# A change to a kernel

A Trainium2 kernel in raw Bass. Each change is traced through the code before it is run; then its result is given, and at the end why.

## The inputs

From the reference program:

~~~python
kernel_name = 'mk_xattn_ffn_d2_seqx_r4_ea1f86'
~~~

The reference program's inputs, by name, type and shape:

~~~text
x: float32 [16, 256, 512]
ctx_2048: float32 [16, 256, 512]
L0_xattn_theta_w: float32 [128, 256]
L0_xattn_theta_b: float32 [128]
L0_xattn_phi_w: float32 [128, 256]
L0_xattn_phi_b: float32 [128]
L0_xattn_g_w: float32 [128, 256]
L0_xattn_g_b: float32 [128]
L0_xattn_ln_gamma: float32 [128, 512]
L0_xattn_ln_beta: float32 [128, 512]
L0_xattn_out_w: float32 [256, 128]
L0_xattn_out_b: float32 [256]
L0_ffn_W_base: float32 [512, 512]
L0_ffn_b_base: float32 [512]
L0_ffn_W_router: float32 [8, 512]
L0_ffn_A_w: float32 [8, 8, 512]
L0_ffn_B_w: float32 [8, 512, 8]
L1_xattn_gamma: float32 []
L1_ffn_router_weight: float32 [512, 64]
L1_ffn_gate_proj: float32 [64, 512, 192]
L1_ffn_up_proj: float32 [64, 512, 192]
L1_ffn_down_proj: float32 [64, 192, 512]
~~~

## The kernel

This version passes the check below. Parts that the changes do not touch are left out, as marked.

~~~python
from contextlib import ExitStack
import numpy as np
import concourse.bass as bass
from concourse import mybir
ALU = mybir.AluOpType
ACT = mybir.ActivationFunctionType
X = mybir.AxisListType.X
F32 = mybir.dt.float32
F32R = mybir.dt.float32r
BF16 = mybir.dt.bfloat16
I32 = mybir.dt.int32
U32 = mybir.dt.uint32
P = 128
EPS = 1e-5
class Waits:
    def __init__(self, engine):
        self.engine, self.reached = engine, {}
    def wait_ge(self, sem, n):
        if self.reached.get(id(sem), 0) < n:
            self.engine.wait_ge(sem, n)
            self.reached[id(sem)] = n
class Count:
    def __init__(self):
        self.n = 0
    def up(self, by=1):
        self.n += by
        return self.n
PREPARE = 64
TENSOR = {"theta": 6, "phi": 6.25, "g": 11.75, "s0": 7, "t0": 13, "lat0": 14.75, "s1": 8.25, "t1": 13.25,
          "lat1": 19.75, "s2": 10.5, "t2": 14.25, "lat2": 20.25, "s3": 11, "t3": 15, "lat3": 21, "mean": 24.25,
          "o0": 28.25, "o1": 28.25, "x0": 33, "b00": 35.25, "b01": 36.25, "b02": 36.5, "b03": 37, "f0": 37.5,
          "x1": 34.25, "b10": 36.5, "b11": 37, "b12": 37.25, "b13": 37.5, "f1": 37.5, "lora": 36, "gated": 37}
SCALAR = {"xn0": 5.75, "xn1": 6, "xn20": 31.25, "xn21": 32.25, "xn40": 38.5, "xn41": 38.75, "theta": 6.25, "phi": 6.5,
          "g": 12, "s0": 9.75, "n0": 10.25, "t0": 13.25, "s1": 10.5, "n1": 11.75, "t1": 13.5, "s2": 11, "n2": 12.25,
          "t2": 14.5, "s3": 11.75, "n3": 12.5, "t3": 16.5, "lat": 21.25, "relu": 28, "k_hi0": 15.5, "k_hi1": 19,
          "x0": 33.5, "x1": 34.5, "gate_exp": 36.5, "gated": 37.25, "q_hi0": 38.75, "q_hi1": 38.75}
VECTOR = {"stats0": 3.75, "stats1": 5.25, "s0": 8.5, "r0": 10, "s1": 10.25, "r1": 11.25, "s2": 10.75, "r2": 12,
          "s3": 11.25, "r3": 12.25, "moments": 22, "mean": 24.5, "scale0": 26.25, "scale1": 26.25, "k_lo0": 32.25,
          "k_lo1": 34, "o0": 28.5, "on0": 28.5, "o1": 28.5, "on1": 28.5, "b0": 37.75, "bn0": 37.75, "b1": 37.75,
          "bn1": 37.75, "lora": 36.25, "lora2": 36.25, "gates0": 36.75, "gates1": 36.75, "q_lo0": 39, "q_lo1": 39.75}
GPSIMD = {"rstd": 5.5, "res0": 9.25, "res1": 10.25, "lat_rstd": 25, "rstd2": 28.75, "rstd4": 38}
SYNC = {"ctx": -11.75, "x": -5.5, "v": 36.75, "k0": 36.25, "k1": 37.5, "k2": 38.5, "k3": 40.5, "q0": 40.5, "q1": 40.5,
        "q2": 40.75, "q3": 41.25}
TENSOR_OUT = {"x0": 38, "x1": 40, "route": 42, "place": 44}
SCALAR_OUT = {"x0": 38.25, "x1": 40.25, "exp": 42.5}
VECTOR_OUT = {"stats0": 10.25, "stats1": 12.75, "rows0": 16.5, "rows1": 17.75, "peak": 42.25, "top0": 43.75,
              "top1": 43.75, "top2": 43.75, "place0": 44.5, "place1": 44.5, "place2": 46.5}
GPSIMD_OUT = {"rstd": 14.25, "send": 63}
SYNC_OUT = {"out": 10}
TENSOR_TAIL = {"sums0": -4, "sums2": -3.5, "sums1": 0.25}
SCALAR_TAIL = {"sums": 0.75, "expand": 2.75}
VECTOR_TAIL = {"inv": 4, "add": 5.5}
TENSOR_MAX = {"max": 1}
SCALAR_MAX = {"max": 1.25}
VECTOR_MAX = {"max_lo": 1.5}
SYNC_MAX = {"max": 1.75}
WEIGHTED = 6.75
LEAD = 5
FIRST_FILLS = 24
FILL_FROM, FILL_SLOTS = 46, 92
def schedule(dims, prepare, tail, maxima, dispatch, core):
    B, HALF, NHEAD, C = dims["B"], dims["HALF"], dims["NHEAD"], dims["T"] // P
    H4 = NHEAD // HALF
    QUAD, SLOTS = C * H4, NHEAD * C
    AHEAD = LEAD * H4
    out = []
    if "fill" in core:
        late = dims["NEXP"] - FIRST_FILLS
        out += [(prepare["k0"] - PREPARE, 0, ("fill", n)) for n in range(FIRST_FILLS)]
        out += [(FILL_FROM + n * FILL_SLOTS / late - PREPARE, 0, ("fill", FIRST_FILLS + n)) for n in range(late)]
    for n in range(B * SLOTS):
        if "key" in core:
            out.append((n, 0, ("key", n)))
        if "score" in core:
            out.append((n - AHEAD, 1, ("score", n)))
        if "add" in core and n // H4 % C == 1:
            out.append((n + 1, 2, ("add", n)))
        if "weighted" in core and n % H4 == 0:
            out.append((n + WEIGHTED, 2, ("pv", n // H4)))
    for quad in range(B * HALF):
        out += [(QUAD * (quad + 1) - AHEAD - 1 + o, 3, ("tail", quad, what)) for what, o in maxima.items()]
        out += [(QUAD * (quad + 1) + o, 3, ("tail", quad, what)) for what, o in tail.items()]
    for b in range(B):
        out += [(SLOTS * b - PREPARE + o, 4, ("prep", b, what)) for what, o in prepare.items()]
        for what, o in dispatch.items():
            for n in range(HALF * dims["TOPK"] if what == "send" else 1):
                out.append((SLOTS * (b + 1) + o + n, 5, ("disp", b, what, n)))
    return [(at, ev) for at, _, ev in sorted(out, key=lambda x: x[:2])]
def bank_stage(ev):
    if ev[0] not in ("prep", "tail", "disp"):
        return None
    what = ev[2]
    if ev[0] == "prep" and what in ("lat0", "lat1", "lat2", "lat3"):
        what = "lat"
    elif ev[0] == "prep" and what[0] in "bf" and what[:2] != "bn":
        what = "b" + what[1]
    elif ev[0] == "tail" and what[:4] == "sums":
# ... lines 98 to 100 left out
    elif ev[0] == "disp" and what in ("peak", "exp"):
        what = "route"
    elif ev[0] == "disp" and what == "place0":
        what = "place"
    return ev[0], what, ev[1]
def build(nc, a, out, out_odd, slots_dram, dims):
    B, HALF, T, L, NHEAD, DQ, NE, NEXP, CAP, TOPK, NRANK = (
        dims[k] for k in ("B", "HALF", "T", "L", "NHEAD", "DQ", "NE", "NEXP", "CAP", "TOPK", "NRANK"))
    C = T // P
    NR = NE * NRANK
    LB0, LB1 = NR, NR + 33
    ROWS = B * HALF * P
    INNER = dims["INNER"]
    IR = INNER - P
    ROW = T + 1 + NEXP
    NSLOT = NEXP * CAP
    SCALE = float(DQ) ** -0.5
    SK = 3 * DQ
    SKM = SK + 2
    HPH = NHEAD // HALF
    W1 = NE + NR
    H4 = NHEAD // HALF
    NX = 4
    NB = 5
    NW = 3
    NY = 4
    NI = 6
    ND = 3
    BC = NHEAD * C
    tensor_order = schedule(dims, TENSOR, TENSOR_TAIL, TENSOR_MAX, TENSOR_OUT, ("key", "score", "weighted"))
    scalar_order = schedule(dims, SCALAR, SCALAR_TAIL, SCALAR_MAX, SCALAR_OUT, ("key",))
    vector_order = schedule(dims, VECTOR, VECTOR_TAIL, VECTOR_MAX, VECTOR_OUT, ("score",))
    gpsimd_order = schedule(dims, GPSIMD, {}, {}, GPSIMD_OUT, ("add",))
    sync_order = schedule(dims, SYNC, {}, SYNC_MAX, SYNC_OUT, ("fill",))
    read_at = {}
    for at, ev in scalar_order + vector_order:
        stage = bank_stage(ev)
        read_at[stage] = max(at, read_at.get(stage, at))
    use, taken, read_last = {}, [0, 0, 0], [-2 * PREPARE] * 3
    for _, ev in tensor_order:
        stage = bank_stage(ev)
        if stage and stage not in use:
            i = min((read_last[i], taken[i], i) for i in range(3))[2]
            use[stage] = 5 + i, taken[i]
            taken[i] += 1
            read_last[i] = read_at[stage]
    stack = ExitStack()
    with stack:
        def sem(name):
            return stack.enter_context(nc.semaphore(name))
        def sb(name, shape, dt=F32, on=stack):
            return on.enter_context(nc.sbuf_tensor(name, shape, dt))
        psum = [stack.enter_context(nc.psum_tensor(f"bank{i}", [P, 512], F32)) for i in range(8)]
        full = [sem(f"bank_full{i}") for i in range(8)]
        free = [sem(f"bank_free{i}") for i in range(8)]
        first_in = sem("first_weights_in")
        weights_in = sem("weights_in")
        x_in = [sem(f"x_in{i}") for i in range(NX)]
        ctx_in = [sem(f"ctx_in{i}") for i in range(2)]
        v_in = [sem(f"v_in{i}") for i in range(2)]
        k_in = [[sem(f"k_in{i}_{hq}") for hq in range(HPH)] for i in range(2)]
        q_in = [[sem(f"q_in{i}_{hq}") for hq in range(HPH)] for i in range(2)]
        slots_filled = sem("slots_filled")
        out_in = [sem(f"out_in{i}") for i in range(NX)]
        sent = [sem(f"sent{i}") for i in range(2)]
        pool_ready = sem("pool_constants_ready")
        dve_ready = sem("dve_constants_ready")
        stack_ones = sem("stack_ones_ready")
        fill_ready = sem("fill_row_ready")
        dve_step = sem("dve_step")
        pool_step = sem("pool_step")
        x_moments = sem("x_moments")
        x_rstd_ok = sem("x_rstd_ok")
        row_moments = sem("row_moments")
        rstd2_ok = sem("rstd2_ok")
        rstd4_ok = sem("rstd4_ok")
        out_moments = sem("out_moments")
        out_rstd_ok = sem("out_rstd_ok")
        xn_ok = sem("xn_ok")
        xn2_ok = sem("xn2_ok")
        xn4_ok = sem("xn4_ok")
        residual_ok = sem("residual_ok")
        prob_ok = sem("prob_ok")
        neg_max_ok = sem("neg_max_ok")
        k_hi_ok = sem("k_hi_ok")
        q_hi_ok = sem("q_hi_ok")
        x3_ok = sem("x3_ok")
        pv_done = sem("pv_done")
        p_sum_ok = sem("p_sum_ok")
        pv_free = sem("pv_free")
        inv_ok = sem("inverse_sums_ok")
        max_in = sem("max_rows_in")
        norm_ok = sem("norm_ok")
        k_lo_ok = sem("k_lo_ok")
        q_lo_ok = sem("q_lo_ok")
        moments_ok = sem("moments_ok")
        lat_var = sem("lat_var")
        lat_rstd = sem("lat_rstd")
        lat_scaled = sem("lat_scaled")
        lat_relu = sem("lat_relu")
        lora_split = sem("lora_weights_split")
        gated_ones = sem("gated_ones_ready")
        gate_diff = sem("gate_diff")
        gate_exp = sem("gate_exp")
        gated_ok = sem("gated_ok")
        max_hi_ok = sem("max_hi_ok")
        lat_centred = sem("lat_centred")
        probs_ok = sem("probs_ok")
        top_ok = sem("top_ok")
        routed_ok = sem("routed_ok")
        p_sum_read = sem("p_sum_read")
        sums_mid = sem("sums_mid")
        rows_ok = sem("rows_ok")
        route_max = sem("route_max")
        mask_ok = sem("mask_ok")
        seen_ok = sem("seen_ok")
        slots_ok = sem("slots_ok")
        weights_of = [sem(f"expert_weights_in{i}") for i in range(NB)]
        down_of = [[sem(f"down_pair_in{i}_{k}") for k in range(2)] for i in range(ND)]
        rows_of = [sem(f"expert_rows_in{i}") for i in range(NB)]
        adds_issued = sem("adds_issued")
        merged = sem("odd_rows_merged")
        added = [[sem(f"added{i}_{q}") for q in range(2)] for i in range(2)]
        xt_hi_ok = sem("xt_hi_ok")
        gu_hi_ok = sem("gu_hi_ok")
        gu_lo_ok = sem("gu_lo_ok")
        dn_hi_ok = sem("dn_hi_ok")
        dn_lo_ok = sem("dn_lo_ok")
        row_ids_ok = sem("row_ids_ok")
        silu_ok = sem("silu_ok")
        ht_hi_ok = sem("ht_hi_ok")
        ht_lo_ok = sem("ht_lo_ok")
        small = ExitStack()
        stack.enter_context(small)
        ident = sb("ident", [P, P])
        ones = sb("ones", [P, P])
        rows = [sb(f"row{i}", [P, HALF, ROW]) for i in range(2)]
        slot_i = [sb(f"slot_i{i}", [P, HALF, TOPK], I32) for i in range(2)]
        def A(name, shape, dt=F32):
            return sb(name, shape, dt, small)
        below = A("below", [P, P], BF16)
        ones16 = A("ones16", [P, P], BF16)
        neg_half = A("neg_half", [P, 2])
        iota8 = A("iota8", [P, NE])
        expert_off = A("expert_off", [P, NEXP])
        row_no = A("row_no", [P, 2])
        theta_w = A("theta_w", [P, HALF, L])
        phi_w = A("phi_w", [P, HALF, L])
        g_w = A("g_w", [P, HALF, L])
        lat_b = A("lat_b", [P, 3])
        ln_gamma = A("ln_gamma", [P, T])
        ln_beta = A("ln_beta", [P, T])
        out_w = A("out_w", [P, HALF * P])
        out_b = A("out_b", [P, HALF])
        base_w = A("base_w", [P, C, T])
        lora_in = A("lora_in", [P, C, NE + NR])
        lora_hi = A("lora_hi", [2 * NR, T], F32R)
        lora_lo = A("lora_lo", [LB1, T], F32R)
        route_w = A("route_w", [P, C, NEXP])
        gamma1 = A("gamma1", [P, 1])
        fill_row = rows[1]
        x_buf = [A(f"x{i}", [P, HALF, T]) for i in range(NX)]
        ctx_buf = [A(f"ctx{i}", [P, HALF, T]) for i in range(2)]
        q_st = [A(f"q_stack{i}", [SKM, NHEAD, T], F32R) for i in range(2)]
        k_st = [A(f"k_stack{i}", [SKM, NHEAD, T], F32R) for i in range(2)]
        v_t = [A(f"v_t{i}", [P, C, NHEAD, DQ]) for i in range(2)]
        max_col = [A(f"max_col{i}", [P, H4, C]) for i in range(2)]
        max_hi = A("max_hi", [H4 * C, P], F32R)
        max_lo = A("max_lo", [H4 * C, P], F32R)
        xn = A("xn", [P, HALF, T])
        xn2 = A("xn2", [P, HALF, T])
        theta = A("theta", [P, T])
        phi = A("phi", [P, T])
        g_sb = A("g_sb", [P, T])
        prob = A("prob", [P, C, T])
# ... lines 276 to 326 left out
        small.close()
        gu = [sb(f"gate_up{i}", [P, C, 2 * INNER]) for i in range(NB)]
        dn = [sb(f"down{i}", [P, 2, T + T // 2]) for i in range(ND)]
        xe = [sb(f"x_slots{i}", [P, 2, ROW]) for i in range(NB)]
        gu_hi, gu_lo = ([sb(f"gate_up_{part}{i}", [P, C, 2 * INNER], F32R) for i in range(NW)] for part in ("hi", "lo"))
        dn_hi, dn_lo = ([sb(f"down_{part}{i}", [P, 2 * T], F32R) for i in range(ND)] for part in ("hi", "lo"))
        dn_mix = [sb(f"down_mixed{i}", [P, 2, T], F32R) for i in range(ND)]
        xt_hi, xt_lo = ([sb(f"x_slots_t_{part}{i}", [P, C, CAP], F32R) for i in range(2)] for part in ("hi", "lo"))
        act_g = [sb(f"silu{i}", [P, 2, CAP]) for i in range(2)]
        hid = [sb(f"hidden_t{i}", [P, 2, CAP]) for i in range(2)]
        ht_hi, ht_lo = ([sb(f"hidden_t_{part}{i}", [P, 2, CAP], F32R) for i in range(2)] for part in ("hi", "lo"))
        ye = [sb(f"y_slots{i}", [P, 2, T]) for i in range(NY)]
        issue_mark = sb("issue_mark", [P, 1])
        row_ids = [sb(f"row_ids{i}", [P, 2, 1], I32) for i in range(NI)]
        N_FIRST = 16 * (3 * HALF + 2)
        N_WEIGHTS = 16 * 11
        N_POOL = 4
        N_ZERO = (ROWS + CAP) // CAP
        N_MERGE = 4
        N_DVE = 1
        U = 2 * NEXP
        full_a = [BC * B // 2] * 4 + [0] + taken
        def sent_before(b):
            return 16 * HALF * TOPK * (b // 2)
        def halves(t):
            return [t[:, i, 0:T] for i in range(HALF)]
        def expert_slots(e_):
            return slots_dram[e_ * CAP:(e_ + 1) * CAP, :].rearrange("(c p) w -> p c w", p=P)
        block = stack.enter_context(nc.Block())
        @block.sync
        def _(e):
            w = Waits(e)
            def load_x(b):
                if b >= NX:
                    w.wait_ge(out_in[b % NX], 16 * (b // NX))
                    w.wait_ge(rows_ok, 2 * (b - NX + 1))
                e.dma_start(x_buf[b % NX][:, :, :], a["x"][b].rearrange("(h p) t -> p h t", p=P)).then_inc(
                    x_in[b % NX], 16)
            def load_ctx(b):
                if b >= 2:
                    bank, n = use["prep", "theta", b - 2]
                    w.wait_ge(full[bank], n + 1)
                    w.wait_ge(k_lo_ok, 2 * (b - 2) + 2)
                    w.wait_ge(residual_ok, 2 * (b - 2) + 2)
                e.dma_start(ctx_buf[b % 2][:, :, :], a["ctx"][b].rearrange("(h p) t -> p h t", p=P)).then_inc(
                    ctx_in[b % 2], 16)
            def load_v(b):
                if b >= 2:
                    w.wait_ge(pv_done, HALF * C * (b - 1))
                e.dma_start(v_t[b % 2][:, :, :, :].rearrange("p c h d -> p c (h d)"),
                            a["ctx_t"][b].rearrange("(c p) d -> p c d", p=P)).then_inc(v_in[b % 2], 16)
            def stack_rows(dst, parts, hq, done):
                for n, part in enumerate(parts):
                    e.dma_start(dst[n * DQ:(n + 1) * DQ, hq:NHEAD:HPH, :].bitcast(F32),
                                part[hq * DQ:(hq + 1) * DQ].bitcast(F32)).then_inc(done[hq], 16)
            def max_rows(quad):
                b, half = divmod(quad, HALF)
                bank, n = use["tail", "max", quad]
                w.wait_ge(free[bank], n + 1)
                heads = slice(half * H4, (half + 1) * H4)
                for row, part in ((SK, max_hi), (SK + 1, max_lo)):
                    dst = q_st[b % 2][row:row + 1, heads, :].rearrange("o h (c q) -> o (h c) q", q=P)
                    e.dma_start(dst.bitcast(F32), part[:, :].bitcast(F32)).then_inc(max_in, 16)
            def stacks_free(b):
                if b >= 2:
                    n = BC * (b - 1)
                    w.wait_ge(full[0], n // 2)
                    w.wait_ge(full[1], n // 2)
                    w.wait_ge(full[2], n // 2)
                    w.wait_ge(full[3], n // 2)
# ... lines 397 to 455 left out
            def load_weights(e_):
                i, k = e_ % NB, e_ // NB
                if k:
                    w.wait_ge(gu_lo_ok, 2 * (e_ - NB) + 2)
                e.dma_start(gu[i][:, :, :], a["gate_up"][e_]).then_inc(weights_of[i], 16)
                pair, odd = divmod(e_, 2)
                if pair >= ND:
                    w.wait_ge(dn_lo_ok, 2 * (pair - ND) + 2)
                e.dma_start(dn[pair % ND][:, odd, :], a["down"][e_]).then_inc(down_of[pair % ND][odd], 16)
            def load_rows(e_):
                i, k = e_ % NB, e_ // NB
                if k:
                    u = 2 * (e_ - NB) + 1
                    w.wait_ge(free[6 + u % 2], full_a[6 + u % 2] + u // 2 + 1)
                    w.wait_ge(row_ids_ok, e_ - NB + 1)
                e.dma_start(xe[i][:, :, :], expert_slots(e_)).then_inc(rows_of[i], 16)
            for e_ in range(3):
                load_weights(e_)
            for i in range(2):
                w.wait_ge(sent[i], sent_before(B))
            load_rows(0)
            load_rows(1)
# ... lines 478 to 492 left out
        def _(e):
            w = Waits(e)
            def take(bank, n):
                if n:
                    w.wait_ge(free[bank], n)
            def turn_of(*stage):
                bank, n = use[stage]
                take(bank, n)
                return psum[bank], full[bank]
            def read(what, b):
                w.wait_ge(free[use["prep", what, b][0]], use["prep", what, b][1] + 1)
            def prepare(b, what):
# ... lines 505 to 525 left out
                elif what in ("s0", "s1", "s2", "s3"):
# ... lines 527 to 529 left out
                    bank, done = turn_of("prep", what, b)
                    e.matmul(bank[:, :], theta[:, c * P:(c + 1) * P], phi[:, :], start=True, stop=True).then_inc(done, 1)
                elif what in ("t0", "t1", "t2", "t3"):
                    j = int(what[1])
                    w.wait_ge(prob_ok, C * (b + 1))
                    bank, done = turn_of("prep", what, b)
                    for c in range(C):
                        m = e.transpose(bank[:, c * P:(c + 1) * P], prob[:, c, j * P:(j + 1) * P], ident[:, :])
                    m.then_inc(done, 1)
                elif what in ("lat0", "lat1", "lat2", "lat3"):
# ... lines 540 to 546 left out
                elif what == "mean":
                    w.wait_ge(moments_ok, b + 1)
                    bank, done = turn_of("prep", what, b)
                    e.matmul(bank[:, 0:2], ones[:, :], lat_mv[:, 0:2], start=True, stop=False)
                    e.matmul(bank[:, 1:2], lat_mv[:, 0:1].to_broadcast([P, P]), lat_mv[:, 0:1], start=False,
                             stop=True).then_inc(done, 1)
                elif what in ("o0", "o1"):
                    k = int(what[1])
                    w.wait_ge(weights_in, N_WEIGHTS)
                    w.wait_ge(lat_relu, b + 1)
                    bank, done = turn_of("prep", what, b)
                    e.matmul(bank[:, :], out_w[:, k * P:(k + 1) * P], lat[:, :], start=True, stop=True).then_inc(done, 1)
                elif what in ("x0", "x1"):
                    k = int(what[1])
                    w.wait_ge(xn2_ok, 2 * b + k + 1)
                    bank, done = turn_of("prep", what, b)
                    for c in range(C):
                        m = e.transpose(bank[:, c * P:(c + 1) * P], xn2[:, k, c * P:(c + 1) * P], ident[:, :])
                    m.then_inc(done, 1)
                elif what == "lora":
# ... lines 567 to 574 left out
                elif what == "gated":
                    w.wait_ge(gated_ok, b + 1)
                    bank, done = turn_of("prep", what, b)
                    for k in range(HALF):
                        m = e.transpose(bank[:, k * P:(k + 1) * P], gated[:, k, :], ident[:, :])
                    m.then_inc(done, 1)
                elif what[0] == "b":
# ... lines 582 to 585 left out
                elif what in ("f0", "f1"):
# ... lines 587 to 591 left out
                    e.matmul(bank[:, :], gated_t[:, k, :], lora_hi[:, :], start=False, stop=False)
                    e.matmul(bank[:, :], gated_b[:, k, :], lora_lo[:, :], start=False, stop=True).then_inc(done, 1)
            def place(n):
                step, h = divmod(n, H4)
                quad, j = divmod(step, C)
                return quad // HALF, quad % HALF * H4 + h, j, h
            def score_chunk(n):
                b, head, c, h = place(n)
                take(2 + n % 2, n // 2)
                if n % BC < HPH:
                    w.wait_ge(q_in[b % 2][h], 16 * 3 * (b // 2 + 1))
                    w.wait_ge(k_in[b % 2][h], 16 * 3 * (b // 2 + 1))
                e.matmul(psum[2 + n % 2][:, :], q_st[b % 2][0:SK, head, c * P:(c + 1) * P], k_st[b % 2][0:SK, head, :],
                         start=True, stop=True).then_inc(full[2 + n % 2], 1)
            def key_chunk(n):
                b, head, j, h = place(n)
                take(n % 2, n // 2)
                if j == 0 and h == 0:
                    w.wait_ge(stack_ones, 2)
                    w.wait_ge(max_in, 16 * 2 * (n // (C * H4) + 1))
                e.matmul(psum[n % 2][:, :], k_st[b % 2][0:SKM, head, j * P:(j + 1) * P], q_st[b % 2][0:SKM, head, :],
                         start=True, stop=True).then_inc(full[n % 2], 1)
            def weighted(step):
                b, head, j, _ = place(H4 * step)
                if j == 0:
                    if step >= C:
                        w.wait_ge(pv_free, step // C)
                    w.wait_ge(v_in[b % 2], 16 * (b // 2 + 1))
                w.wait_ge(free[0], H4 // 2 * (step + 1))
                w.wait_ge(free[1], H4 // 2 * (step + 1))
                for h in range(H4):
                    m = e.matmul(psum[4][h * DQ:(h + 1) * DQ, :], v_t[b % 2][:, j, head + h, :], p_t[step % 2][:, h, :],
                                 start=j == 0, stop=j == C - 1)
                m.then_inc(pv_done, 1)
            def finish_quad(quad, what):
                bank, done = turn_of("tail", what[:4], quad)
                if what == "max":
                    n = C * H4 * (quad + 1) // 2
                    w.wait_ge(free[2], n)
                    w.wait_ge(free[3], n)
                    cols = max_col[quad % 2][:, :, :].rearrange("p h c -> p (h c)")
                    e.transpose(bank[0:H4 * C, 0:P], cols, ident[:, :]).then_inc(done, 1)
                elif what == "sums0":
                    w.wait_ge(p_sum_ok, H4 * (quad + 1))
                    for h in range(H4):
                        m = e.matmul(bank[h * DQ:(h + 1) * DQ, :], ones[:, 0:DQ], p_sum[:, h, :], start=True, stop=False)
                    m.then_inc(p_sum_read, 1)
                elif what in ("sums2", "sums1"):
                    step = C * quad + (C - 2 if what == "sums2" else C - 1)
                    w.wait_ge(free[0], H4 // 2 * (step + 1))
                    w.wait_ge(free[1], H4 // 2 * (step + 1))
                    for h in range(H4):
                        m = e.matmul(bank[h * DQ:(h + 1) * DQ, :], ones[:, 0:DQ], p_t[step % 2][:, h, :], start=False,
                                     stop=what == "sums1")
                    m.then_inc(done if what == "sums1" else sums_mid, 1)
            def dispatch(b, what, _):
                if what in ("x0", "x1"):
                    k = int(what[1])
                    w.wait_ge(rows_ok, 2 * b + k + 1)
                    bank, done = turn_of("disp", what, b)
                    for c in range(C):
                        m = e.transpose(bank[:, c * P:(c + 1) * P], rows[b % 2][:, k, c * P:(c + 1) * P], ident[:, :])
                    m.then_inc(done, 1)
                elif what == "route":
                    for k in range(HALF):
                        bank, n = use["disp", f"x{k}", b]
                        w.wait_ge(free[bank], n + 1)
                    bank, done = turn_of("disp", what, b)
                    for k in range(HALF):
                        for c in range(C):
                            m = e.matmul(bank[:, k * NEXP:(k + 1) * NEXP], x_t4[:, k, c, :], route_w[:, c, :],
                                         start=c == 0, stop=c == C - 1)
                    m.then_inc(done, 1)
                elif what == "place":
                    w.wait_ge(mask_ok, b + 1)
                    w.wait_ge(dve_ready, N_DVE)
                    if b:
                        w.wait_ge(seen_ok, b)
                    bank, done = turn_of("disp", what, b)
                    for k in range(HALF):
                        dst = bank[:, k * NEXP:(k + 1) * NEXP]
                        e.matmul(dst, below[:, :], mask[:, k, :], start=True, stop=False)
                        for kk in range(k):
                            e.matmul(dst, ones16[:, :], mask[:, kk, :], start=False, stop=False)
                        m = e.matmul(dst, ones16[:, :], seen[:, :], start=False, stop=True)
                    m.then_inc(done, 1)
            w.wait_ge(first_in, N_FIRST)
            w.wait_ge(pool_ready, N_POOL)
            for _, ev in tensor_order:
                if ev[0] == "prep":
                    prepare(ev[1], ev[2])
                elif ev[0] == "score":
                    score_chunk(ev[1])
                elif ev[0] == "key":
                    key_chunk(ev[1])
                elif ev[0] == "pv":
                    weighted(ev[1])
                elif ev[0] == "tail":
                    finish_quad(ev[1], ev[2])
                elif ev[0] == "disp":
                    dispatch(*ev[1:])
            w.wait_ge(slots_ok, B)
            def turn(u):
                e_, s = divmod(u, 2)
                i = e_ % NB
                if u >= 2:
                    w.wait_ge(free[s], full_a[s] + e_)
                w.wait_ge(rows_of[i], 16 * (e_ // NB + 1))
                for c in range(C):
                    m = e.transpose(psum[s][:, c * P:(c + 1) * P], xe[i][:, s, c * P:(c + 1) * P], ident[:, :])
                m.then_inc(full[s], 1)
            def up(e_, part):
                nw, bank = e_ % NW, 2 + 2 * (e_ % 2) + part // 2
                dst = psum[bank][:, part % 2 * CAP:(part % 2 + 1) * CAP]
                cols = slice(part * P, (part + 1) * P)
                if part != 1 and e_ >= 2:
                    w.wait_ge(free[bank], full_a[bank] + e_ // 2)
                if part == 0:
                    w.wait_ge(free[0], full_a[0] + e_ + 1)
                    w.wait_ge(free[1], full_a[1] + e_ + 1)
                    w.wait_ge(gu_lo_ok, 2 * e_ + 2)
                for c in range(C):
                    e.matmul(dst, gu_hi[nw][:, c, cols], xt_hi[e_ % 2][:, c, :], start=c == 0, stop=False)
                    e.matmul(dst, gu_lo[nw][:, c, cols], xt_hi[e_ % 2][:, c, :], start=False, stop=False)
                    m = e.matmul(dst, gu_hi[nw][:, c, cols], xt_lo[e_ % 2][:, c, :], start=False, stop=c == C - 1)
                if part:
                    m.then_inc(full[bank], 1)
            def down(u):
                e_, s = divmod(u, 2)
                pair, odd = divmod(e_, 2)
                hi, lo, mix = dn_hi[pair % ND], dn_lo[pair % ND], dn_mix[pair % ND][:, odd, :]
                cols, rows_ = slice(odd * T, (odd + 1) * T), slice(s * P, (s + 1) * P)
                h_hi, h_lo = ht_hi[e_ % 2], ht_lo[e_ % 2]
                bk = psum[6 + s]
                if u >= 2:
                    w.wait_ge(free[6 + s], full_a[6 + s] + e_)
                w.wait_ge(ht_lo_ok, e_ + 1)
                w.wait_ge(dn_lo_ok, 2 * pair + 2)
                e.matmul(bk[:, :], h_hi[:, 0, rows_], hi[:, cols], start=True, stop=False)
                e.matmul(bk[:, :], h_hi[:, 0, rows_], lo[:, cols], start=False, stop=False)
                e.matmul(bk[:, :], h_hi[:, 1, rows_], mix, start=False, stop=False)
                e.matmul(bk[:, :], h_lo[:, 0, rows_], hi[:, cols], start=False, stop=False)
                e.matmul(bk[:, :], h_lo[:, 1, rows_], mix, start=False, stop=True).then_inc(full[6 + s], 1)
            for t in range(-2, NEXP):
                for part in range(3):
# ... lines 737 to 744 left out
        def _(e):
            w = Waits(e)
            def filled(*stage):
                bank, n = use[stage]
                w.wait_ge(full[bank], n + 1)
                return psum[bank], free[bank]
            def made(*stage):
                bank, n = use[stage]
                w.wait_ge(full[bank], n + 1)
            def stacked(done, b):
                for hq in range(HPH):
                    w.wait_ge(done[b % 2][hq], 16 * 3 * (b // 2 + 1))
            def norm_apply(dst, src, r, off, i, done):
                e.activation(dst[:, i, :], src[:, i, :], ACT.Identity, bias=off[:, i:i + 1], scale=r[:, i:i + 1]).then_inc(
                    done, 1)
# ... lines 760 to 844 left out
            def key_chunk(n):
# ... lines 846 to 849 left out
                if step >= 2:
# ... lines 851 to 856 left out
                    else:
                        made("tail", "sums", quad)
                e.activation(p_t[step % 2][:, h, :], psum[n % 2][:, :], ACT.Exp, scale=SCALE).then_inc(free[n % 2], 1)
            def finish_quad(quad, what):
                if what == "max":
                    bank, _ = filled("tail", "max", quad)
                    if quad:
                        w.wait_ge(max_in, 16 * 2 * quad)
                    e.copy(max_hi[:, :], bank[0:H4 * C, 0:P]).then_inc(max_hi_ok, 1)
                elif what == "sums":
                    bank, done = filled("tail", "sums", quad)
                    if quad:
                        w.wait_ge(pv_free, quad)
                    e.activation(sum_sb[:, :], bank[:, :], ACT.Ln).then_inc(done, 1)
                elif what == "expand":
                    bank, n = use["tail", "sums", quad]
                    w.wait_ge(free[bank], n + 1)
                    e.activation(sum_sb[:, :], sum_sb[:, :], ACT.Exp, scale=-1.0).then_inc(inv_ok, 1)
            def dispatch(b, what, _):
                if what in ("x0", "x1"):
                    k = int(what[1])
                    if b:
                        made("disp", "route", b - 1)
                    bank, done = filled("disp", what, b)
                    e.copy(x_t4[:, k, :, :], bank[:, :].rearrange("p (c q) -> p c q", c=C)).then_inc(done, 1)
                elif what == "exp":
                    bank, done = filled("disp", "route", b)
                    w.wait_ge(route_max, b + 1)
                    w.wait_ge(slots_ok, b)
                    for k in range(HALF):
                        o = e.activation(r_exp[:, k, :], bank[:, k * NEXP:(k + 1) * NEXP], ACT.Exp,
                                         bias=r_max[:, k:k + 1], accum_out=r_sum[:, k:k + 1])
                    o.then_inc(done, 1)
# ... lines 890 to 901 left out
            def up_done(e_):
                bank = 3 + 2 * (e_ % 2)
                w.wait_ge(full[bank], full_a[bank] + e_ // 2 + 1)
            def turn(u):
                e_, s = divmod(u, 2)
                w.wait_ge(full[s], full_a[s] + e_ + 1)
                if e_ >= 2:
                    up_done(e_ - 2)
                e.copy(xt_hi[e_ % 2][:, :, s * P:(s + 1) * P], psum[s][:, :].rearrange("p (c q) -> p c q", c=C)).then_inc(
                    xt_hi_ok, 1)
            def gate(e_, part):
                bank = 2 + 2 * (e_ % 2) + part
                w.wait_ge(full[bank], full_a[bank] + e_ // 2 + 1)
                if e_ >= 2:
                    w.wait_ge(free[bank], full_a[bank] + e_ // 2)
                rows_ = slice(0, P if part == 0 else IR)
                to = slice(0, P) if part == 0 else slice(IR, P)
                e.activation(act_g[e_ % 2][to, part, :], psum[bank][rows_, 0:CAP], ACT.Silu).then_inc(silu_ok, 1)
            def hidden_hi(e_):
                for bank in (2 + 2 * (e_ % 2), 3 + 2 * (e_ % 2)):
                    w.wait_ge(free[bank], full_a[bank] + e_ // 2 + 1)
                if e_ >= 2:
                    w.wait_ge(full[6], full_a[6] + e_ - 1)
                    w.wait_ge(full[7], full_a[7] + e_ - 1)
                e.copy(ht_hi[e_ % 2][:, :, :], hid[e_ % 2][:, :, :]).then_inc(ht_hi_ok, 1)
            def down(u):
                e_, s = divmod(u, 2)
                w.wait_ge(full[6 + s], full_a[6 + s] + e_ + 1)
                if e_ >= NY:
                    w.wait_ge(added[(e_ - NY) % 2][s], 16 * ((e_ - NY) // 2 + 1))
                e.activation(ye[e_ % NY][:, s, :], psum[6 + s][:, :], ACT.Copy,
                             scale=xe[e_ % NB][:, s, T + 1 + e_:T + 2 + e_]).then_inc(free[6 + s], 1)
            def split_gate_up(e_, half):
                i, nw = e_ % NB, e_ % NW
                cs = slice(half * C // 2, (half + 1) * C // 2)
                w.wait_ge(weights_of[i], 16 * (e_ // NB + 1))
                if e_ >= NW:
                    up_done(e_ - NW)
                e.copy(gu_hi[nw][:, cs, :], gu[i][:, cs, :]).then_inc(gu_hi_ok, 1)
# ... lines 941 to 961 left out
        def _(e):
# ... lines 963 to 965 left out
            def filled(*stage):
                bank, n = use[stage]
                w.wait_ge(full[bank], n + 1)
                return psum[bank], free[bank]
            def read(*stage):
                bank, n = use[stage]
                w.wait_ge(free[bank], n + 1)
            def made(*stage):
                bank, n = use[stage]
                w.wait_ge(full[bank], n + 1)
            def norm_stats(src, st, m, i, done):
                e.bn_stats(st[:, i, :], src[i]).then_inc(dve_step, 1)
                w.wait_ge(dve_step, step.up())
                e.bn_aggr(m[:, i, :], st[:, i, :]).then_inc(done, 1)
            def prepare(b, what):
# ... lines 981 to 988 left out
                elif what in ("s0", "s1", "s2", "s3"):
                    c = int(what[1])
                    e.tensor_reduce(neg_max[:, c:c + 1], bank[:, :], X, ALU.max, negate=True).then_inc(neg_max_ok, 1)
                elif what in ("r0", "r1", "r2", "r3"):
                    c = int(what[1])
# ... lines 994 to 1084 left out
            def score_chunk(n):
                step_, h = divmod(n, H4)
                quad, c = divmod(step_, C)
                if c == 0 and h == 0 and quad >= 2:
                    made("tail", "max", quad - 2)
                w.wait_ge(full[2 + n % 2], n // 2 + 1)
                e.tensor_reduce(max_col[quad % 2][:, h, c:c + 1], psum[2 + n % 2][:, :], X, ALU.max,
                                negate=True).then_inc(free[2 + n % 2], 1)
            def finish_quad(quad, what):
                if what == "max_lo":
                    bank, done = filled("tail", "max", quad)
                    w.wait_ge(max_hi_ok, quad + 1)
                    if quad:
                        w.wait_ge(max_in, 16 * 2 * quad)
                    e.tensor_tensor(max_lo[:, :], bank[0:H4 * C, 0:P], max_hi[:, :].bitcast(F32), ALU.subtract).then_inc(done, 1)
                elif what == "inv":
                    w.wait_ge(first_in, N_FIRST)
                    w.wait_ge(pv_done, C * (quad + 1))
                    w.wait_ge(inv_ok, quad + 1)
                    if quad:
                        w.wait_ge(x3_ok, quad)
                    e.scalar_tensor_tensor(out=head_sb[:, :], in0=psum[4][:, :], scalar=gamma1[:, 0:1], in1=sum_sb[:, :],
                                           op0=ALU.mult, op1=ALU.mult).then_inc(pv_free, 1)
                elif what == "add":
                    b, half = divmod(quad, HALF)
                    xb = x_buf[b % NX]
                    w.wait_ge(pv_free, quad + 1)
                    e.tensor_tensor(xb[:, half, :], xb[:, half, :], head_sb[:, :], ALU.add).then_inc(x3_ok, 1)
            def dispatch(b, what, _):
# ... lines 1114 to 1120 left out
                elif what in ("rows0", "rows1"):
                    k = int(what[4])
                    w.wait_ge(out_rstd_ok, b + 1)
                    if b >= 2:
                        w.wait_ge(sent[b % 2], sent_before(b))
                    if b % 2:
                        w.wait_ge(slots_filled, 16 * (NEXP + 1 + N_ZERO))
# ... lines 1128 to 1131 left out
                elif what == "peak":
                    bank, _ = filled("disp", "route", b)
                    both = bank[:, 0:HALF * NEXP].rearrange("p (k n) -> p k n", k=HALF)
                    e.tensor_reduce(r_max[:, :], both, X, ALU.max).then_inc(dve_step, 1)
                    w.wait_ge(dve_step, step.up())
                    e.tensor_scalar(r_max[:, :], r_max[:, :], -1.0, None, ALU.mult).then_inc(route_max, 1)
                elif what == "top0":
                    read("disp", "route", b)
                    e.reciprocal(r_inv[:, :], r_sum[:, :]).then_inc(dve_step, 1)
                    w.wait_ge(dve_step, step.up())
# ... lines 1142 to 1162 left out
                elif what == "place0":
                    bank, done = filled("disp", "place", b)
                    w.wait_ge(routed_ok, b + 1)
                    both = bank[:, 0:HALF * NEXP].rearrange("p (k n) -> p k n", k=HALF)
# ... lines 1167 to 1170 left out
                elif what == "place1":
                    made("disp", "place", b)
                    w.wait_ge(mask_ok, b + 1)
                    e.tensor_tensor(seen[:, :], seen[:, :], mask[:, 0, :], ALU.add).then_inc(dve_step, 1)
                    w.wait_ge(dve_step, step.up())
                    e.tensor_tensor(seen[:, :], seen[:, :], mask[:, 1, :], ALU.add).then_inc(seen_ok, 1)
                elif what == "place2":
                    read("disp", "place", b)
                    e.tensor_tensor(grid[:, :, :], grid[:, :, :], over[:, :, :], ALU.add).then_inc(dve_step, 1)
                    w.wait_ge(dve_step, step.up())
# ... lines 1181 to 1201 left out
            def copy_ids(e_):
                i = e_ % NB
                w.wait_ge(rows_of[i], 16 * (e_ // NB + 1))
                if e_ >= NI:
                    w.wait_ge(added[(e_ - NI) % 2][0], 16 * ((e_ - NI) // 2 + 1))
                    w.wait_ge(added[(e_ - NI) % 2][1], 16 * ((e_ - NI) // 2 + 1))
                e.tensor_copy(row_ids[e_ % NI][:, :, :], xe[i][:, :, T:T + 1].bitcast(I32)).then_inc(row_ids_ok, 1)
            def turn(u):
                e_, s = divmod(u, 2)
                w.wait_ge(xt_hi_ok, u + 1)
                if e_ >= 2:
                    bank = 3 + 2 * (e_ % 2)
                    w.wait_ge(full[bank], full_a[bank] + e_ // 2)
                rows_ = slice(s * P, (s + 1) * P)
                e.tensor_tensor(xt_lo[e_ % 2][:, :, rows_], psum[s][:, :].rearrange("p (c q) -> p c q", c=C),
                                xt_hi[e_ % 2][:, :, rows_].bitcast(F32), ALU.subtract).then_inc(free[s], 1)
            def up(e_, part):
                bank = 2 + 2 * (e_ % 2) + part
                w.wait_ge(silu_ok, 2 * e_ + part + 1)
                if part == 0:
                    if e_ >= 2:
                        w.wait_ge(ht_hi_ok, e_ - 1)
                    e.tensor_tensor(hid[e_ % 2][:, 0, :], psum[bank][:, CAP:2 * CAP], act_g[e_ % 2][:, 0, :],
                                    ALU.mult).then_inc(free[bank], 1)
                else:
                    up_part, gate_part = psum[bank][IR:P, 0:CAP], act_g[e_ % 2][IR:P, 1, :]
                    e.tensor_tensor(hid[e_ % 2][IR:P, 1, :], up_part, gate_part, ALU.mult)
                    e.tensor_tensor(hid[e_ % 2][0:IR, 1, :], up_part, gate_part, ALU.mult).then_inc(free[bank], 1)
            def hidden_lo(e_):
                w.wait_ge(ht_hi_ok, e_ + 1)
                e.tensor_tensor(ht_lo[e_ % 2][:, :, :], hid[e_ % 2][:, :, :], ht_hi[e_ % 2][:, :, :].bitcast(F32),
                                ALU.subtract).then_inc(ht_lo_ok, 1)
            def gate_up_rest(e_, half):
                i, nw = e_ % NB, e_ % NW
                cs = slice(half * C // 2, (half + 1) * C // 2)
                w.wait_ge(gu_hi_ok, 2 * e_ + half + 1)
                e.tensor_tensor(gu_lo[nw][:, cs, :], gu[i][:, cs, :], gu_hi[nw][:, cs, :].bitcast(F32),
                                ALU.subtract).then_inc(gu_lo_ok, 1)
            def split_down(part):
                pair, odd = divmod(part, 2)
                i, at, cols = pair % ND, odd * IR, slice(odd * T, (odd + 1) * T)
                w.wait_ge(down_of[i][0], 16 * (pair // ND + 1))
                w.wait_ge(down_of[i][1], 16 * (pair // ND + 1))
                if pair >= ND:
                    u = 4 * (pair - ND) + 3
                    w.wait_ge(full[6 + u % 2], full_a[6 + u % 2] + u // 2 + 1)
                    w.wait_ge(dn_lo_ok, part - 2 * ND + 1)
                mix = dn_mix[i][at:at + IR, odd, :].rearrange("p (k t) -> p k t", k=2)
                e.tensor_copy(mix, dn[i][at:at + IR, :, T:])
                e.tensor_copy(dn_hi[i][:, cols], dn[i][:, odd, 0:T]).then_inc(dn_hi_ok, 1)
            def down_rest(part):
                pair, odd = divmod(part, 2)
                i, at, to, cols = pair % ND, odd * IR, (1 - odd) * IR, slice(odd * T, (odd + 1) * T)
                w.wait_ge(dn_hi_ok, part + 1)
                mix = dn_mix[i][:, odd, :].rearrange("p (k t) -> p k t", k=2)
                e.tensor_tensor(mix[to:to + IR], dn[i][at:at + IR, :, T:], mix[at:at + IR].bitcast(F32), ALU.subtract)
                e.tensor_tensor(dn_lo[i][:, cols], dn[i][:, odd, 0:T], dn_hi[i][:, cols].bitcast(F32),
                                ALU.subtract).then_inc(dn_lo_ok, 1)
# ... lines 1260 to 1279 left out
        def _(e):
            w = Waits(e)
            def norm_rstd(m, r, done, off=None):
                e.tensor_scalar(r[:, :], m[:, :, 1], EPS, None, ALU.add).then_inc(pool_step, 1)
                w.wait_ge(pool_step, step.up())
                o = e.tensor_tensor(r[:, :], r[:, :], neg_half[:, :], ALU.pow)
                if off is not None:
                    o.then_inc(pool_step, 1)
                    w.wait_ge(pool_step, step.up())
                    e.tensor_tensor(off[:, :], m[:, :, 0], r[:, :], ALU.mult).then_inc(pool_step, 1)
                    w.wait_ge(pool_step, step.up())
                    o = e.tensor_scalar(off[:, :], off[:, :], -1.0, None, ALU.mult)
                o.then_inc(done, 1)
# ... lines 1293 to 1321 left out
                    w.wait_ge(lat_var, b + 1)
                    e.tensor_scalar(lat_all[:, 3:4], lat_all[:, 2:3], -1.0, EPS, ALU.mult, ALU.add).then_inc(pool_step, 1)
                    w.wait_ge(pool_step, step.up())
                    e.tensor_tensor(lat_all[:, 3:4], lat_all[:, 3:4], neg_half[:, 0:1], ALU.pow).then_inc(lat_rstd, 1)
                elif what == "rstd2":
                    w.wait_ge(row_moments, 4 * b + 2)
                    w.wait_ge(xn4_ok, 2 * b)
                    norm_rstd(row_mv, row_rstd, rstd2_ok, row_off)
                elif what == "rstd4":
                    w.wait_ge(row_moments, 4 * b + 4)
                    w.wait_ge(xn2_ok, 2 * b + 2)
                    norm_rstd(row_mv, row_rstd, rstd4_ok, row_off)
                elif what == "rstd":
                    w.wait_ge(x_moments, 2 * b + 2)
                    w.wait_ge(xn_ok, 2 * b)
                    norm_rstd(x_mv, x_rstd, x_rstd_ok, x_off)
                    if b == 0:
                        w.wait_ge(x_rstd_ok, 1)
                        for i in range(2):
                            e.memset(k_st[i][SK:SKM, :, :].bitcast(F32), 1.0).then_inc(stack_ones, 1)
                            w.wait_ge(stack_ones, i + 1)
            def add_weights(n):
                step, h = divmod(n, H4)
                quad = step // C
                w.wait_ge(free[(n - H4) % 2], (n - H4) // 2 + 1)
                w.wait_ge(free[n % 2], n // 2 + 1)
                w.wait_ge(p_sum_read, quad)
                e.tensor_tensor(p_sum[:, h, :], p_t[(step - 1) % 2][:, h, :], p_t[step % 2][:, h, :],
                                ALU.add).then_inc(p_sum_ok, 1)
            def dispatch(b, what, place=0):
                if what == "rstd":
                    w.wait_ge(out_moments, 2 * b + 2)
                    w.wait_ge(rows_ok, 2 * b)
                    norm_rstd(row_mv4, row_rstd4, out_rstd_ok)
                elif what == "send":
                    k, n = divmod(place, TOPK)
                    w.wait_ge(slots_ok, b + 1)
                    w.wait_ge(slots_filled, 16 * (NEXP + 1 + N_ZERO))
                    e.indirect_dma_start(
                        out=slots_dram, in_=rows[b % 2][:, k, :], in_offset=None,
                        out_offset=bass.IndirectOffsetOnAxis(ap=slot_i[b % 2][:, k, n:n + 1].bitcast(U32), axis=0),
                        bounds_check=NSLOT - 1, oob_is_err=False).then_inc(sent[b % 2], 16)
            step = Count()
            e.memset(ident[:, :], 0.0).then_inc(pool_step, 1)
            w.wait_ge(pool_step, step.up())
            e.affine_select(out=ident[:, :], in_=ident[:, :], compare_op=ALU.not_equal, fill=1.0, base=0,
                            pattern=[[-1, P]], channel_multiplier=1).then_inc(pool_ready, 1)
            e.memset(ones[:, :], 1.0).then_inc(pool_ready, 1)
            e.memset(ones16[:, :], 1.0).then_inc(pool_step, 1)
            w.wait_ge(pool_step, step.up())
            e.affine_select(out=below[:, :], in_=ones16[:, :], compare_op=ALU.is_gt, fill=0.0, base=0, pattern=[[1, P]],
                            channel_multiplier=-1).then_inc(pool_ready, 1)
            e.memset(neg_half[:, :], -0.5)
            e.iota(iota8[:, :], pattern=[[1, NE]], base=0, channel_multiplier=0, allow_small_or_imprecise_dtypes=True)
            e.iota(expert_off[:, :], pattern=[[CAP, NEXP]], base=1, channel_multiplier=0,
                   allow_small_or_imprecise_dtypes=True)
            e.memset(fill_row[:, :, :], 0.0).then_inc(pool_step, 1)
            w.wait_ge(pool_step, step.up())
            for c in range(2):
                e.iota(fill_row[:, c, T:T + 1].bitcast(I32), pattern=[[0, 1]], base=ROWS + c * P,
                       channel_multiplier=1).then_inc(fill_ready, 1)
            e.iota(row_no[:, :], pattern=[[P, 2]], base=0, channel_multiplier=1,
                   allow_small_or_imprecise_dtypes=True).then_inc(pool_ready, 1)
            for _, ev in gpsimd_order:
                if ev[0] == "prep":
                    prepare(ev[1], ev[2])
                elif ev[0] == "add":
                    add_weights(ev[1])
                elif ev[0] == "disp":
                    dispatch(*ev[1:])
            def add_rows(u):
                e_, q = divmod(u, 2)
                if q == 0:
                    w.wait_ge(row_ids_ok, e_ + 1)
                    if e_ >= 2:
                        w.wait_ge(added[e_ % 2][0], 16 * ((e_ - 2) // 2 + 1))
                        w.wait_ge(added[e_ % 2][1], 16 * ((e_ - 2) // 2 + 1))
                w.wait_ge(free[6 + q], full_a[6 + q] + e_ + 1)
                e.indirect_dma_start(
                    out=out_odd if e_ % 2 else out, out_offset=bass.IndirectOffsetOnAxis(ap=row_ids[e_ % NI][:, q, :].bitcast(U32), axis=0),
# ... lines 1402 to 1415 left out
def kernel(x, ctx_2048, L0_xattn_theta_w, L0_xattn_theta_b, L0_xattn_phi_w, L0_xattn_phi_b, L0_xattn_g_w,
# ... lines 1417 to 1422 left out
    B, rows, T = x.shape
    HALF = rows // P
    NE, NRANK, _ = L0_ffn_A_w.shape
    NEXP, D, INNER = L1_ffn_gate_proj.shape
    dims = dict(B=B, HALF=HALF, T=T, L=L0_xattn_theta_w.shape[0], NHEAD=8, DQ=rows // 8, NE=NE, NRANK=NRANK,
                NEXP=NEXP, CAP=2 * (2 * 512 * 8) // NEXP, TOPK=8, INNER=INNER, LORA_SCALE=16.0 / NRANK)
    CAP = dims["CAP"]
# ... lines 1430 to 1451 left out
    aps = {k[3:]: nc.dram_tensor(k, v.shape, mybir.dt.from_np(v.dtype), kind="ExternalInput").ap()
           for k, v in arrays.items()}
    out = nc.dram_tensor("out_rows", (B * rows + CAP, T), F32, kind="ExternalOutput").ap()
    slots = nc.dram_tensor("slot_rows", (NEXP * CAP, T + 1 + NEXP), F32, kind="Internal").ap()
    out_odd = nc.dram_tensor("out_rows_odd", (B * rows + CAP, T), F32, kind="Internal").ap()
# ... lines 1457 to 1460 left out
~~~

## The check

Each version is built for the chip and then run in the instruction-level simulator with its race detector on. The run must end, and the outputs must be finite and agree with the reference within bounds. A version can fail by a data race, a semaphore race, a deadlock, NaN or inf, wrong values, a read of memory that it has not written, or a refusal by the build. The simulator fills memory that was never written with NaN and refuses most reads of bytes that still belong to an earlier tile. The race detector takes semaphore waits and drains, with what follows from them, as order. Queue order serves between TensorE's matmuls and transposes, except in the row-tile case below; on another engine it does not order a compute instruction's write after an earlier compute instruction's read, whatever the distance. It also counts as data races, when nothing orders them, two engines on one PSUM bank and 32-partition quadrant, reads included; two matmuls from different row tiles of one tiling mode into one bank and quadrant; and two Pool instructions in which different Q7 cores both read or both write the same 16 partitions, the cores being counted from each operand's start partition. A wait on an engine's compute instruction covers its earlier compute instructions. Most reads of SBUF or PSUM bytes last written under another tensor's name are refused, padding included.

## Change 1, to the kernel above

~~~diff
--- before.py
+++ after.py
@@ -56,6 +56,7 @@
 SYNC_MAX = {"max": 1.75}
 WEIGHTED = 6.75
 LEAD = 5
+KEEP_BUSY = {"route": 12, "place": 28}
 FIRST_FILLS = 24
 FILL_FROM, FILL_SLOTS = 46, 92
 def schedule(dims, prepare, tail, maxima, dispatch, core):
@@ -163,6 +164,7 @@
         slots_filled = sem("slots_filled")
         out_in = [sem(f"out_in{i}") for i in range(NX)]
         sent = [sem(f"sent{i}") for i in range(2)]
+        last_sends = sem("last_sends_begun")
         pool_ready = sem("pool_constants_ready")
         dve_ready = sem("dve_constants_ready")
         stack_ones = sem("stack_ones_ready")
@@ -234,6 +236,7 @@
         stack.enter_context(small)
         ident = sb("ident", [P, P])
         ones = sb("ones", [P, P])
+        sends_mark = sb("sends_mark", [P, 1])
         rows = [sb(f"row{i}", [P, HALF, ROW]) for i in range(2)]
         slot_i = [sb(f"slot_i{i}", [P, HALF, TOPK], I32) for i in range(2)]
         def A(name, shape, dt=F32):
@@ -675,6 +678,10 @@
                             e.matmul(dst, ones16[:, :], mask[:, kk, :], start=False, stop=False)
                         m = e.matmul(dst, ones16[:, :], seen[:, :], start=False, stop=True)
                     m.then_inc(done, 1)
+            def keep_busy(count):
+                w.wait_ge(free[0], full_a[0])
+                for _ in range(count):
+                    e.matmul(psum[0][:, 0:P], ident[:, :], ident[:, :], start=True, stop=True)
             w.wait_ge(first_in, N_FIRST)
             w.wait_ge(pool_ready, N_POOL)
             for _, ev in tensor_order:
@@ -690,7 +697,11 @@
                     finish_quad(ev[1], ev[2])
                 elif ev[0] == "disp":
                     dispatch(*ev[1:])
+                    if ev[1] == B - 2 or ev[1:3] == (B - 1, "route"):
+                        keep_busy(KEEP_BUSY.get(ev[2], 0))
             w.wait_ge(slots_ok, B)
+            w.wait_ge(last_sends, 1)
+            keep_busy(32)
             def turn(u):
                 e_, s = divmod(u, 2)
                 i = e_ % NB
@@ -1357,6 +1368,8 @@
                     k, n = divmod(place, TOPK)
                     w.wait_ge(slots_ok, b + 1)
                     w.wait_ge(slots_filled, 16 * (NEXP + 1 + N_ZERO))
+                    if (b, place) == (B - 1, 12):
+                        e.memset(sends_mark[:, :], 0.0).then_inc(last_sends, 1)
                     e.indirect_dma_start(
                         out=slots_dram, in_=rows[b % 2][:, k, :], in_offset=None,
                         out_offset=bass.IndirectOffsetOnAxis(ap=slot_i[b % 2][:, k, n:n + 1].bitcast(U32), axis=0),
~~~

### Trace

1. The hunks in order.
 - `KEEP_BUSY` is a new dict: "route" 12, "place" 28.
 - `last_sends` is a new semaphore.
 - `sends_mark`, `[P, 1]` F32, is a new SBUF tensor on the main stack, between `ones` and `rows`.
 - `keep_busy(count)` on TensorE waits on `free[0]` and issues matmuls of `ident` by `ident` into `psum[0][:, 0:P]`.
 - The TensorE loop calls it after dispatch events of batch B-2 and after "route" of batch B-1. After the loop there is a wait on `last_sends` and `keep_busy(32)`.
 - The Pool's `send` memsets `sends_mark` before the indirect DMA at (B-1, 12), incrementing `last_sends`.

2. Sizes. `NHEAD=8`, `HALF=2`, so `H4=4`. `theta[:, c * P:(c + 1) * P]` for four stages "s0".."s3", and the slices of 512-wide banks, give C = 4 and T = 512. Then `BC = 32`, `SLOTS = 32`, `QUAD = 16`. `full_a[0] = BC * B // 2 = 16B`. With B = 4 as an example, `full_a[0]` is 64.

3. Can the wait `w.wait_ge(free[0], full_a[0])` be met at its first call? In the attention phase `free[0]` rises once per even key chunk, from the scalar Exp: `.then_inc(free[n % 2], 1)`. There are 32B chunks, half of them even, so the total is exactly 16B. TensorE must have issued every key chunk first. Keys sit at times 0 to 32B-1. Dispatch of batch B-2 sits at `SLOTS * (B - 1) + o`: "x0" at 32B+6, "x1" at 32B+8, "route" at 32B+10, "place" at 32B+12. All come after the last key, so even `keep_busy(0)` after "x0" waits only for work already issued.

4. Could the scalar engine be stuck before its last Exp on something TensorE issues later than 32B+6? The last key's scalar lines are partly left out. But the unchanged tail already has TensorE waiting for that count: "sums1" of the last quad, at 32B+0.25, has `step = 8B-1` and waits `free[0] >= H4 // 2 * (step + 1) = 2 * 8B = 16B`. That is the same value, reached earlier in the same stream. `Waits.reached` for `free[0]` therefore already holds 16B, and the new wait emits nothing. No new edge arises, hence no cycle here.

5. Who else touches bank 0? Stage banks are `5 + i`, scores use 2 and 3, weighted values 4, keys 0 and 1. Bank 0's attention-phase reader is the Exp on `psum[n % 2]`, and its completion is what `free[0]` counts. At 16B the last even Exp has finished, so no other engine is in bank 0. The Trainium skill's PSUM page treats two engines in one bank and quadrant at once as a collision; here the wait separates them.

6. After the filler: `turn(0)` transposes into `psum[0]` with no wait for u < 2. That is TensorE after TensorE; the skill's page on TensorE states that matmuls start and complete in program order. The scalar reads bank 0 only after `full[0] >= full_a[0] + 1`, which only the last transpose of `turn(0)` supplies, since the filler increments nothing. Vector reads after `xt_hi_ok`. Could filler values leak into `xt_hi`? The four transposes cover columns 0 to 511, including 0 to 127, and overwrite them.

7. Row tiles in bank 0: the filler contracts over 128 partitions from partition 0; the key matmuls contract over `SKM = 98` rows from partition 0, and the transposes use all 128. No pair uses distinct row tiles of one mode. Accumulation: each filler has `start=True, stop=True`; no accumulation group is open in bank 0, and the zero region stays in that bank. Groups open in other banks are untouched.

8. Operands of the filler: `ident` is written by the Pool memset, then affine_select with `pool_ready`; TensorE waits `pool_ready >= N_POOL` before the loop. `ident` is on the main stack, so `small.close()` does not reuse it, and it is finite. Both operands are fp32 `[128, 128]` in SBUF, output is fp32 in PSUM: legal.

9. Conditions: `ev = ("disp", b, what, n)`, so `ev[1:3] == (B - 1, "route")` compares correctly. Batch B-1 "route" is at 32B+42, filler 12. Between "route" and "place" the fillers only delay TensorE; they need no later event. The trailing `keep_busy(32)` again has its wait met.

10. Does `last_sends` always reach 1? `send` events have n from 0 to `HALF * TOPK - 1 = 15`, passed as `place`, so (B-1, 12) occurs once. Before it the Pool waits `slots_ok >= B` and `slots_filled`. TensorE waits `slots_ok >= B` just before anyway. `slots_filled` is fed by the sync engine's fills, scheduled in its own order and needed already by send 0 of batch 0. Nothing the Pool needs up to place 12 is issued by TensorE after its loop, so no cycle forms. One incrementer, one waiter, one value: no semaphore ambiguity.

11. Pool neighbours of the memset: indirect DMAs reading `rows` and `slot_i`, neither overlapping `sends_mark`. It is written once, never read, starts at partition 0, so each Q7 core writes its own sixteen partitions. Four bytes keep fp32 alignment for `rows`.

12. Space: expert phase in bytes: `gu` 30720, `dn` 18432, `xe` 21800, the gate-up splits 36864, the down splits 24576, `dn_mix` 12288, `xt` 16384, `silu` and `hid` 8192, `ht` 8192, `ye` 16384, the rest near 10 KB, taking INNER = 192, NEXP = 32. That is near 204 KB against about 213 KB. The attention phase total cannot be formed, and the growth is one small tensor. Semaphores: roughly 150 of 256 on the core, of which some are reserved.

13. Weighing: no fault found. The riskiest new access is the filler's write into bank 0 during batch B-2's dispatch, closed by `w.wait_ge(free[0], full_a[0])`, a count "sums1" has already reached. The forecast is that the version passes.

Verdict before the run: it passes the check (chance of passing: 95 in 100).

### Result

The version passed the check. It also gave the right result on a Trainium2 chip.

## Why change 1 passed

A near version failed with a semaphore race:

~~~text
SemaphoreRace: PE (I-6762) waits for semaphore $148 sent1 >= 1984, which can be met by Pool (I-22319) (incremented it to 1808), Pool (I-22322) (incremented it to 1824), Pool (I-22325) (incremented it to 1840), Pool (I-22328) (incremented it to 1856), Pool (I-22331) (incremented it to 1872), Pool (I-22334) (incremented it to 1888), Pool (I-22337) (incremented it to 1904), Pool (I-22340) (incremented it to 1920), Pool (I-22343) (incremented it to 1936), Pool (I-22346) (incremented it to 1952), Pool (I-22349) (incremented it to 1968), Pool (I-22352) (incremented it to 1984) and also by Pool (I-22331) (incremented it to 1872), Pool (I-22334) (incremented it to 1888), Pool (I-22337) (incremented  [cut]
~~~

From that version to this one:

~~~diff
--- before.py
+++ after.py
@@ -165,4 +165,5 @@
         out_in = [sem(f"out_in{i}") for i in range(NX)]
         sent = [sem(f"sent{i}") for i in range(2)]
+        last_sends = sem("last_sends_begun")
         pool_ready = sem("pool_constants_ready")
         dve_ready = sem("dve_constants_ready")
@@ -236,4 +237,5 @@
         ident = sb("ident", [P, P])
         ones = sb("ones", [P, P])
+        sends_mark = sb("sends_mark", [P, 1])
         rows = [sb(f"row{i}", [P, HALF, ROW]) for i in range(2)]
         slot_i = [sb(f"slot_i{i}", [P, HALF, TOPK], I32) for i in range(2)]
@@ -699,5 +701,5 @@
                         keep_busy(KEEP_BUSY.get(ev[2], 0))
             w.wait_ge(slots_ok, B)
-            w.wait_ge(sent[(B - 1) % 2], sent_before(B) - 16 * 4)
+            w.wait_ge(last_sends, 1)
             keep_busy(32)
             def turn(u):
@@ -1367,4 +1369,6 @@
                     w.wait_ge(slots_ok, b + 1)
                     w.wait_ge(slots_filled, 16 * (NEXP + 1 + N_ZERO))
+                    if (b, place) == (B - 1, 12):
+                        e.memset(sends_mark[:, :], 0.0).then_inc(last_sends, 1)
                     e.indirect_dma_start(
                         out=slots_dram, in_=rows[b % 2][:, k, :], in_offset=None,
~~~

The easiest place to break was the final pacing wait on TensorE. It should pass once the last batch's sends have begun. The near version counted DMA completions: `w.wait_ge(sent[(B - 1) % 2], sent_before(B) - 16 * 4)`.

The message gives 1984 for that wait, so `sent_before(B)` is 2048 and B is 16. Batch B-1 takes `sent1` from 1792 to 2048 in sixteen sends of 16. Nothing orders their completions, so different sets of increments can reach 1984. The message lists the twelve from 1808 to 1984, then a second set whose printed part starts at 1872 before the text is cut. That is the semaphore race. The Trainium skill's DMA page likewise warns against DMAs in flight sharing one semaphore.

The passing version waits on `last_sends` >= 1. Its only increment is the Pool's `e.memset(sends_mark[:, :], 0.0).then_inc(last_sends, 1)`, issued once, at `(B - 1, 12)`. One increment can meet the wait, so nothing is ambiguous. The `sent[i]` wait at the full `sent_before(B)`, before `load_rows(0)`, stays.

The filler's write to bank 0 is held by `w.wait_ge(free[0], full_a[0])`, at 16B = 256, which "sums1" of the last quad has already waited for.

The trace in hindsight. The forecast was right. Step 10 decided it: "One incrementer, one waiter, one value: no semaphore ambiguity" is exactly what separates this version from the near one. Steps 3 to 5 close the bank 0 risk; the times 32B+6 and 32B+42, step 8B-1 and count 16B recount correctly. B is 16 by the message, so the count is 256; the trace's 64 was marked as an example.

Two false numbers, both in step 12. "roughly 150 of 256" is one; the printed `sem` calls make 133 with `last_sends`. "NEXP = 32" is the other: `xe`, with shape `[P, 2, ROW]`, is loaded from `CAP` rows, so `CAP` is 256, and `CAP=2 * (2 * 512 * 8) // NEXP` then makes NEXP 64. With that `xe` is 23080 bytes rather than 21800, and the expert phase recounts to about 206 KB rather than 204, still under the step's 213. The attention-phase total was left open there, and the pass settles that it fits. Step 4 touched left-out scalar lines but closed on the printed "sums1" wait.

To carry over. When a wait is added to pace one engine by another's DMAs, check whether its threshold is a partial count of DMAs in flight on one semaphore; such a count can be met by different completions, while a single increment from an engine instruction cannot.
